# A change to a kernel

A Trainium2 kernel in Tile for eight cores. Each change is traced through the code before it is run; then its result is given, and at the end why.

## The inputs

From the reference program:

~~~python
kernel_name = 'mk_seq_preln_d1_jaxref_r4_0fe826'
_drawn_inputs = setup_float32
def setup_float32(seed: int=0):
    np.random.seed(seed)
    _w = jnp.asarray
    def _L0_attn_setup():
        import jax, jax.numpy as jnp
        import numpy as np
        N_HEADS = 16
        key = jax.random.key(0)
        ks = jax.random.split(key, 6)
        B, C, E = (2, 512, 256)
        s = 1.0 / np.sqrt(E)
        return {'x': jax.random.normal(ks[0], (B, C, E), jnp.float32), 'Wq': jax.random.normal(ks[1], (E, E), jnp.float32) * s, 'Wk': jax.random.normal(ks[2], (E, E), jnp.float32) * s, 'Wv': jax.random.normal(ks[3], (E, E), jnp.float32) * s, 'Wo': jax.random.normal(ks[4], (E, E), jnp.float32) * s, 'bo': jnp.zeros((E,), jnp.float32)}
    _L0_attn_in = _L0_attn_setup()
    def _L0_ffn_setup():
        import jax, jax.numpy as jnp
        import numpy as np
        BLOCK_SIZE = 32
        FP6_E2M3_MAX = 7.5
        def _build_fp6_e2m3_grid():
            vals = set()
            for bits in range(64):
                s = bits >> 5 & 1
                e = bits >> 3 & 3
                m = bits & 7
                v = m / 8.0 if e == 0 else (1.0 + m / 8.0) * 2.0 ** (e - 1)
                vals.add(-v if s else v)
            return np.array(sorted(vals), dtype=np.float32)
        _GRID = jnp.asarray(_build_fp6_e2m3_grid())
        def _nearest_on_grid(x, grid):
            idx = jnp.clip(jnp.searchsorted(grid, x), 0, grid.shape[0] - 1)
            idx_lo = jnp.maximum(idx - 1, 0)
            v_hi = grid[idx]
            v_lo = grid[idx_lo]
            return jnp.where(jnp.abs(x - v_lo) <= jnp.abs(x - v_hi), v_lo, v_hi)
        def _mx_quantize(t, eps=1e-30):
            rows, K = t.shape
            blocks = t.reshape(rows, K // BLOCK_SIZE, BLOCK_SIZE)
            scales = jnp.maximum(jnp.max(jnp.abs(blocks), axis=-1) / FP6_E2M3_MAX, eps)
            q = _nearest_on_grid(blocks / scales[..., None], _GRID)
            return (q, scales)
        key = jax.random.key(0)
        k1, k2, k3 = jax.random.split(key, 3)
        x = jax.random.normal(k1, (8, 2048, 256), dtype=jnp.float32)
        weight = jax.random.normal(k2, (256, 256), dtype=jnp.float32) * 0.02
        bias = jax.random.normal(k3, (256,), dtype=jnp.float32) * 0.02
        return {'x': x, 'weight': weight, 'bias': bias}
    _L0_ffn_in = _L0_ffn_setup()
    _d = {'L0_attn_x': _L0_attn_in['x'], 'L0_attn_Wq': _L0_attn_in['Wq'], 'L0_attn_Wk': _L0_attn_in['Wk'], 'L0_attn_Wv': _L0_attn_in['Wv'], 'L0_attn_Wo': _L0_attn_in['Wo'], 'L0_attn_bo': _L0_attn_in['bo'], 'L0_ffn_weight': _L0_ffn_in['weight'], 'L0_ffn_bias': _L0_ffn_in['bias']}
    _x0 = _d['L0_attn_x']
    _d['L0_attn_x'] = jax.random.normal(jax.random.fold_in(jax.random.key(0), 1), (4, 2048, 256), dtype=_x0.dtype)
    del _x0
    return _d
def setup_float32(seed=0):
    import zlib
    import numpy as np
    out = dict(_drawn_inputs(seed))
    spreads = {'L0_attn_bo': (0.0, 0.1)}
    factors = {'L0_ffn_bias': 2.938}
    for name, (base, spread) in spreads.items():
        noise = np.random.default_rng([zlib.crc32(name.encode()), seed]).standard_normal(out[name].shape)
        drawn = base * np.exp(spread * noise) if base else spread * noise
        out[name] = jnp.asarray(drawn.astype(out[name].dtype))
    for name, factor in factors.items():
        out[name] = (out[name] * factor).astype(out[name].dtype)
    return out
def setup_inputs():
    return {k: jnp.asarray(v).astype(jnp.bfloat16) for k, v in setup_float32(0).items()}
~~~

## The kernel

This version passes the check below.

~~~python
from concourse import mybir
import concourse.bass as bass
from concourse.kernels.custom_comms.mesh import tile_mesh_allgather_device
A = mybir.AluOpType
F = mybir.dt.float32
B = mybir.dt.bfloat16
I = mybir.dt.int32
AF = mybir.ActivationFunctionType
X = mybir.AxisListType.X
ET = mybir.EngineType
GROUPS = [list(range(8))]
NT = 16
EPS = 1e-5
VW = 18
CHUNKS = [[0, 1], [2, 3], [4, 5], [6], [7]]
LAG = 3
def input_shard_spec():
    return {"L0_attn_x": (("core_a", "core_b"), None, None)}
def kernel(tc, ins, outs):
    nc = tc.nc
    out = outs[0]
    x = ins["L0_attn_x"]
    wts = {n: ins["L0_attn_W" + n] for n in "qkvo"}
    wf, bo, bf = ins["L0_ffn_weight"], ins["L0_attn_bo"], ins["L0_ffn_bias"]
    with (
        tc.sbuf_pool(name="cst", bufs=1) as cp,
        tc.sbuf_pool(name="wk", bufs=2) as wp,
        tc.psum_pool(name="ps", bufs=1) as pp,
        tc.manual_schedule(engines={ET.PE, ET.Activation, ET.DVE}),
    ):
        xall = cp.tile([128, NT, 256], B, name="xall")
        xv = x[0].rearrange("(t r) e -> r t e", r=128)
        w = {n: cp.tile([128, 2, 256], B, name="w" + n) for n in "qkvo"}
        wfs = cp.tile([128, 2, 256], B, name="wfs")
        nc.sync.dma_start(out=xall[:, 0:2, :], in_=xv[:, 0:2, :])
        nc.scalar.dma_start(out=xall[:, 2:4, :], in_=xv[:, 2:4, :])
        nc.sync.dma_start(out=w["k"][:], in_=wts["k"].rearrange("(k p) n -> p k n", p=128))
        nc.scalar.dma_start(out=w["q"][:], in_=wts["q"].rearrange("(k p) n -> p k n", p=128))
        nc.sync.dma_start(out=xall[:, 4:8, :], in_=xv[:, 4:8, :])
        nc.scalar.dma_start(out=w["v"][:], in_=wts["v"].rearrange("(k p) n -> p k n", p=128))
        nc.sync.dma_start(out=w["o"][:], in_=wts["o"].rearrange("(k p) n -> p k n", p=128))
        nc.sync.dma_start(out=xall[:, 8:16, :], in_=xv[:, 8:16, :])
        nc.sync.dma_start(out=wfs[:], in_=wf.rearrange("(k p) n -> p k n", p=128))
        bo1 = cp.tile([1, 256], B, name="bo1")
        nc.sync.dma_start(out=bo1[:], in_=bo[:].rearrange("(o n) -> o n", o=1))
        bf1 = cp.tile([1, 256], B, name="bf1")
        nc.sync.dma_start(out=bf1[:], in_=bf[:].rearrange("(o n) -> o n", o=1))
        par = nc.sync.snap(nc.sync.partition_id() % 2)
        qoff = nc.tensor.snap(nc.tensor.partition_id() % 2 * 64)
        moff = nc.gpsimd.snap(nc.gpsimd.partition_id() % 2 * 64)
        xq = cp.tile([128, 8, 256], B, name="xq")
        xqv = x[0].rearrange("(u b h r) e -> b r h u e", b=2, h=2, r=64)
        for b in range(2):
            nc.sync.dma_start(out=xq[64 * b : 64 * b + 64, :, :], in_=xqv[b][:, bass.ds(par, 1), :, :])
        ident = cp.tile([128, 128], B, name="ident")
        nc.gpsimd.memset(ident[:], 0.0)
        nc.gpsimd.affine_select(out=ident[:], in_=ident[:], compare_op=A.not_equal, fill=1.0, base=0,
                                pattern=[[-1, 128]], channel_multiplier=1)
        pm = cp.tile([128, 2], F, name="pm")
        it = cp.tile([128, 1], I, name="it")
        nc.gpsimd.iota(it[:], pattern=[[0, 1]], base=0, channel_multiplier=1)
        nc.vector.tensor_scalar(it[:], it[:], 4, 1, op0=A.logical_shift_right, op1=A.bitwise_and)
        nc.vector.tensor_copy(pm[:, 1:2], it[:])
        nc.vector.tensor_scalar(pm[:, 0:1], pm[:, 1:2], -1.0, 1.0, op0=A.mult, op1=A.add)
        epsc = cp.tile([128, 1], F, name="epsc")
        nc.vector.memset(epsc[:], EPS)
        tri = cp.tile([128, 128], B, name="tri")
        nc.gpsimd.memset(tri[:], 1.0)
        nc.gpsimd.affine_select(out=tri[:], in_=tri[:], compare_op=A.is_ge, fill=0.0, base=0,
                                pattern=[[1, 128]], channel_multiplier=-1)
        mask = cp.tile([128, 64], B, name="mask")
        nc.gpsimd.tensor_copy(mask[:], tri[:, bass.ds(moff, 64)])
        ones = cp.tile([1, 128], B, name="ones")
        nc.gpsimd.memset(ones[:], 1.0)
        vaug = cp.tile([128, NT, 16, VW], B, name="vaug")
        nc.gpsimd.memset(vaug[:, 0:4, :, 16:18], 1.0)
        phs = []
        for i in range(6):
            ph = cp.tile([128, 2, 2, 2, 128], B, name=f"ph{i}")
            nc.gpsimd.memset(ph[:, :, :, :, 0:64], 0.0)
            phs.append(ph)
        nc.gpsimd.memset(vaug[:, 4:16, :, 16:18], 1.0)
        xnT = cp.tile([128, 2, NT * 128], B, name="xnT")
        kT = cp.tile([128, 2, NT * 128], B, name="kT")
        qT = cp.tile([128, 2, 2, 1024], B, name="qT")
        xT4 = xnT[:].rearrange("p e (t r) -> p e t r", r=128)
        def stats(g):
            st = wp.tile([128, 4, 6], F, name="st")
            mv = wp.tile([128, 4, 2], F, name="mv", bufs=3)
            for i in range(4):
                nc.vector.bn_stats(st[:, i], xall[:, 4 * g + i])
            for i in range(4):
                nc.vector.bn_aggr(mv[:, i], st[:, i])
            return mv
        def normed(g, mv, rs):
            xn = wp.tile([128, 4, 256], B, name="xn")
            for i in range(4):
                nc.vector.tensor_scalar(xn[:, i], xall[:, 4 * g + i], mv[:, i, 0:1], rs[:, i : i + 1],
                                        op0=A.subtract, op1=A.mult)
            return xn
        def transposed(g, xn):
            tp = pp.tile([128, 2, 512], B, name="tp", tag="m", bufs=1)
            for i in range(4):
                for e in range(2):
                    nc.tensor.transpose(tp[:, e, 128 * i : 128 * i + 128],
                                        xn[:, i, 128 * e : 128 * e + 128], ident[:])
            return tp
        def k_mm(g, m, ps):
            cs = slice(512 * g, 512 * g + 512)
            for e in range(2):
                nc.tensor.matmul(ps, lhsT=w["k"][:, e, 128 * m : 128 * m + 128], rhs=xnT[:, e, cs],
                                 start=e == 0, stop=e == 1)
        def q_mm(g, m, ps):
            for e in range(2):
                nc.tensor.matmul(ps, lhsT=w["q"][:, e, 128 * m : 128 * m + 128],
                                 rhs=xT4[:, e, 4 * g : 4 * g + 4, bass.ds(qoff, 64)], start=e == 0, stop=e == 1)
        def q_evac(g, hp, ms, ps):
            nc.vector.tensor_scalar(qT[:, hp, ms, 256 * g : 256 * g + 256], ps, pm[:, hp : hp + 1], None, op0=A.mult)
        def v_mm(g, t2, ps):
            for i in range(2):
                t = 4 * g + 2 * t2 + i
                for e in range(2):
                    nc.tensor.matmul(ps[:, i], lhsT=xnT[:, e, 128 * t : 128 * t + 128], rhs=w["v"][:, e],
                                     start=e == 0, stop=e == 1)
        def v_evac(g, t2, ps):
            t = 4 * g + 2 * t2
            nc.vector.tensor_copy(vaug[:, t : t + 2, :, 0:16], ps.rearrange("p t (h d) -> p t h d", d=16))
        def first_stage():
            cs = slice(0, 512)
            mv = stats(0)
            rs = wp.tile([128, 4], F, name="rs")
            nc.scalar.activation(rs[:], mv[:, :, 1], AF.Sqrt, bias=epsc[:])
            nc.vector.reciprocal(rs[:], rs[:])
            dummy = wp.tile([128, 1], F, name="dummy")
            nc.scalar.activation(dummy[:], epsc[:], AF.Exp)
            xn = normed(0, mv, rs)
            tp = transposed(0, xn)
            nc.vector.tensor_copy(xnT[:, 0, cs], tp[:, 0])
            nc.scalar.copy(xnT[:, 1, cs], tp[:, 1])
            psk = pp.tile([128, 2, 512], F, name="psk0", tag="s", bufs=3)
            psq = pp.tile([128, 2, 512], F, name="psq0", tag="s", bufs=3)
            k_mm(0, 0, psk[:, 0])
            q_mm(0, 0, psq[:, 0, 0:256])
            nc.scalar.copy(kT[:, 0, cs], psk[:, 0])
            k_mm(0, 1, psk[:, 1])
            q_mm(0, 1, psq[:, 1, 0:256])
            nc.scalar.copy(kT[:, 1, cs], psk[:, 1])
            mv1 = stats(1)
            q_evac(0, 0, 0, psq[:, 0, 0:256])
            vh, t = newton_start(mv1[:, :, 1], 4)
            rs1 = wp.tile([128, 4], F, name="rs")
            newton_end(rs1[:], vh, t, 4)
            q_evac(0, 1, 0, psq[:, 0, 0:256])
            q_evac(0, 0, 1, psq[:, 1, 0:256])
            q_evac(0, 1, 1, psq[:, 1, 0:256])
            return mv1, rs1
        def newton_start(var, n):
            vh = wp.tile([128, n], F, name=f"rs_v{n}")
            nc.vector.tensor_scalar(vh[:], var, 1.0, EPS, op0=A.mult, op1=A.add)
            t = wp.tile([128, n], I, name=f"rs_t{n}")
            nc.vector.tensor_single_scalar(t[:], vh[:].bitcast(I), 1, op=A.logical_shift_right)
            nc.vector.tensor_scalar(t[:], t[:], -1.0, 1597463007.0, op0=A.mult, op1=A.add)
            return vh, t
        def newton_end(y, vh, t, n):
            cur = t[:].bitcast(F)
            for i in range(2):
                a = wp.tile([128, n], F, name=f"rs_a{n}")
                nc.gpsimd.tensor_tensor(a[:], cur, cur, op=A.mult)
                nc.gpsimd.tensor_tensor(a[:], a[:], vh[:], op=A.mult)
                nc.gpsimd.tensor_scalar(a[:], a[:], -0.5, 1.5, op0=A.mult, op1=A.add)
                nc.gpsimd.tensor_tensor(y, cur, a[:], op=A.mult)
                cur = y
        def values(g):
            for t2 in range(2):
                ps = pp.tile([128, 2, 256], F, name="psv", tag="m", bufs=1)
                v_mm(g, t2, ps[:])
                yield 0, True, True
                v_evac(g, t2, ps[:])
        def stage_in(g, mv=None, rs=None):
            if mv is None:
                st = wp.tile([128, 4, 6], F, name="st")
                mv = wp.tile([128, 4, 2], F, name="mv", bufs=3)
                for i in range(4):
                    nc.vector.bn_stats(st[:, i], xall[:, 4 * g + i])
                    if i == 1:
                        yield 0, False, False
                for i in range(4):
                    nc.vector.bn_aggr(mv[:, i], st[:, i])
                rs = wp.tile([128, 4], F, name="rs")
                vh, t = newton_start(mv[:, :, 1], 4)
                newton_end(rs[:], vh, t, 4)
                yield 2500, False, False
            xn = normed(g, mv, rs)
            yield 0, True, False
            tp = transposed(g, xn)
            yield 0, True, True
            nc.vector.tensor_copy(xnT[:, :, 512 * g : 512 * g + 512], tp[:])
            for m in range(2):
                ps = pp.tile([128, 512], F, name="psk", tag="m", bufs=1)
                k_mm(g, m, ps[:])
                yield 0, True, True
                nc.vector.tensor_copy(kT[:, m, 512 * g : 512 * g + 512], ps[:])
            psq = pp.tile([128, 2, 256], F, name="psq", tag="m", bufs=1)
            for m in range(2):
                q_mm(g, m, psq[:, m])
            yield 0, True, True
            for hp in range(2):
                q_evac(g, hp, slice(0, 2), psq[:])
            scored.add(g)
            yield from values(g)
        scored = {0}
        def scales(v, rs75, tag):
            bm = wp.tile([128, 8], F, name=tag + "bm")
            nc.vector.tensor_reduce(bm[:], v.rearrange("p (b k) -> p b k", k=32), axis=X, op=A.max,
                                    apply_absolute_value=True)
            return bm
        def quantize(eng, v, bm, rs, rs75, xd, tag):
            sc = wp.tile([128, 8], F, name=tag + "sc")
            nc.vector.tensor_scalar(sc[:], bm[:], rs75, 1e-30, op0=A.mult, op1=A.max)
            ri = wp.tile([128, 8], F, name=tag + "ri")
            nc.vector.reciprocal(ri[:], sc[:])
            if rs is not None:
                nc.vector.tensor_scalar(ri[:], ri[:], rs, None, op0=A.mult)
            t = wp.tile([128, 256], F, name=tag + "t")
            nc.vector.tensor_tensor(t[:].rearrange("p (b k) -> p b k", k=32), v.rearrange("p (b k) -> p b k", k=32),
                                    ri[:].unsqueeze(2).broadcast_to([128, 8, 32]), op=A.mult)
            c = wp.tile([128, 256], F, name=tag + "c")
            nc.vector.tensor_single_scalar(c[:].bitcast(I), t[:].bitcast(I), 0x7F800000, op=A.bitwise_and)
            nc.vector.tensor_scalar(c[:], c[:], 1.0, 1.5 * 2.0**20, op0=A.max, op1=A.mult)
            u = wp.tile([128, 256], F, name=tag + "u")
            eng.tensor_tensor(u[:], t[:], c[:], op=A.add)
            eng.tensor_tensor(u[:], u[:], c[:], op=A.subtract)
            eng.tensor_tensor(xd.rearrange("p (b k) -> p b k", k=32), u[:].rearrange("p (b k) -> p b k", k=32),
                              sc[:].unsqueeze(2).broadcast_to([128, 8, 32]), op=A.mult)
        wdT = cp.tile([128, 2, 256], B, name="wdT")
        xres = cp.tile([128, 8, 256], F, name="xres")
        bfb = cp.tile([128, 256], F, name="bfb")
        def stage_w():
            ps = pp.tile([128, 2, 256], F, name="psb", tag="m", bufs=1)
            nc.tensor.matmul(ps[:, 0], lhsT=ones[:], rhs=bo1[:], start=True, stop=True)
            nc.tensor.matmul(ps[:, 1], lhsT=ones[:], rhs=bf1[:], start=True, stop=True)
            yield 0, True, True
            bob = cp.tile([128, 256], F, name="bob")
            nc.vector.tensor_copy(bob[:], ps[:, 0])
            nc.vector.tensor_copy(bfb[:], ps[:, 1])
            wvs = []
            for m in range(2):
                wv = wp.tile([128, 256], F, name="wv")
                nc.gpsimd.tensor_copy(wv[:], wfs[:, m])
                wvs.append(wv)
            nc.gpsimd.tensor_tensor(xres[:], xq[:], bob[:].unsqueeze(1).broadcast_to([128, 8, 256]), op=A.add)
            wds = []
            yield 1500, False, False
            for m in range(2):
                wd = wp.tile([128, 256], B, name="wd")
                quantize(nc.gpsimd, wvs[m][:], scales(wvs[m][:], None, "qw"), None, 1.0 / 7.5, wd[:], "qw")
                wds.append(wd)
                yield 2000, m == 1, False
            yield 4000, True, False
            for m in range(2):
                tp = pp.tile([128, 2, 128], B, name="tpw", tag="m", bufs=1)
                for e in range(2):
                    nc.tensor.transpose(tp[:, e], wds[m][:, 128 * e : 128 * e + 128], ident[:])
                yield 0, True, True
                nc.vector.tensor_copy(wdT[:, :, 128 * m : 128 * m + 128], tp[:])
        every = cp.tile([128, 8, 8, 256], B, name="every")
        ov = out.rearrange("n (u b h r) e -> u b r n h e", u=8, b=2, h=2, r=64)
        ctxs = [cp.tile([128, 256], B, name=f"ctxs{i}") for i in range(8)]
        def ctx_T(u, e, cT):
            tp = pp.tile([128, 128], B, name="tpc1", tag="m", bufs=1)
            nc.tensor.transpose(tp[:], ctxs[u][:, 128 * e : 128 * e + 128], ident[:])
            nc.vector.tensor_copy(cT[:, e], tp[:])
        def wo_mm(cT):
            ps = pp.tile([128, 256], F, name="pso", tag="m", bufs=1)
            for e in range(2):
                nc.tensor.matmul(ps[:], lhsT=cT[:, e], rhs=w["o"][:, e], start=e == 0, stop=e == 1)
            return ps
        def post_in(u, ps):
            x1 = wp.tile([128, 256], F, name="x1")
            nc.vector.tensor_tensor(x1[:], ps[:], xres[:, u], op=A.add)
            st = wp.tile([128, 6], F, name="st2")
            mv = wp.tile([128, 2], F, name="mv2")
            nc.vector.bn_stats(st[:], x1[:])
            nc.vector.bn_aggr(mv[:], st[:])
            return x1, mv
        def biased(x1):
            x1b = wp.tile([128, 256], F, name="x1b", bufs=3)
            nc.gpsimd.tensor_tensor(x1b[:], x1[:], bfb[:], op=A.add)
            return x1b
        def centred(x1, mv):
            xc = wp.tile([128, 256], F, name="xc")
            nc.vector.tensor_scalar(xc[:], x1[:], mv[:, 0:1], None, op0=A.subtract)
            return xc, scales(xc[:], None, "qx")
        def post_out(u, xd, x1b, tail):
            tp = pp.tile([128, 2, 128], B, name="tpx", tag="m", bufs=1)
            for e in range(2):
                nc.tensor.transpose(tp[:, e], xd[:, 128 * e : 128 * e + 128], ident[:])
            yield 0, True, True
            xT = wp.tile([128, 2, 128], B, name="xT")
            nc.vector.tensor_copy(xT[:], tp[:])
            ps = pp.tile([128, 256], F, name="psf", tag="m", bufs=1)
            for e in range(2):
                nc.tensor.matmul(ps[:], lhsT=xT[:, e], rhs=wdT[:, e], start=e == 0, stop=e == 1)
            yield 0, True, True
            mine = wp.tile([128, 256], B, name="mine")
            nc.vector.tensor_tensor(mine[:], ps[:], x1b[:], op=A.add)
            tile_mesh_allgather_device(tc, every[:, u], mine[:], "R p f -> S p R f", replica_groups=GROUPS)
            for b in range(2):
                for h in range(2):
                    eng = nc.sync if (b == 0 or not tail) else nc.scalar
                    eng.dma_start(out=ov[u, b][:, :, h, :],
                                  in_=every[64 * b : 64 * b + 64, u].rearrange("r (n h) e -> r n h e", h=2)[:, :, h, :])
        def post(u):
            cT = wp.tile([128, 2, 128], B, name="cT")
            tp = pp.tile([128, 2, 128], B, name="tpc", tag="m", bufs=1)
            for e in range(2):
                nc.tensor.transpose(tp[:, e], ctxs[u][:, 128 * e : 128 * e + 128], ident[:])
            yield 0, True, True
            nc.vector.tensor_copy(cT[:], tp[:])
            ps = wo_mm(cT)
            yield 0, True, True
            x1, mv = post_in(u, ps)
            rs = wp.tile([128, 2], F, name="rs2")
            vh, t = newton_start(mv[:, 1:2], 1)
            newton_end(rs[:, 0:1], vh, t, 1)
            nc.gpsimd.tensor_scalar(rs[:, 1:2], rs[:, 0:1], 1.0 / 7.5, 0.0, op0=A.mult, op1=A.add)
            x1b = biased(x1)
            xc, bm = centred(x1, mv)
            yield 2500, False, False
            xd = wp.tile([128, 256], B, name="xd")
            quantize(nc.gpsimd, xc[:], bm, rs[:, 0:1], rs[:, 1:2], xd[:], "qx")
            yield 4500, True, False
            yield from post_out(u, xd, x1b, False)
        cT_tail = cp.tile([128, 2, 128], B, name="cT_tail")
        def tail_a(u):
            ctx_T(u, 0, cT_tail)
            yield 0, True, False
        def tail_b(u):
            ctx_T(u, 1, cT_tail)
            x1, mv = post_in(u, wo_mm(cT_tail))
            x1b = biased(x1)
            rs = wp.tile([128, 2], F, name="rs2")
            nc.scalar.activation(rs[:, 0:1], mv[:, 1:2], AF.Sqrt, bias=epsc[:])
            xc, bm = centred(x1, mv)
            nc.vector.reciprocal(rs[:, 0:1], rs[:, 0:1])
            nc.vector.tensor_scalar(rs[:, 1:2], rs[:, 0:1], 1.0 / 7.5, None, op0=A.mult)
            xd = wp.tile([128, 256], B, name="xd")
            quantize(nc.vector, xc[:], bm, rs[:, 0:1], rs[:, 1:2], xd[:], "qx")
            yield from post_out(u, xd, x1b, True)
        rounds = []
        for c, qts in enumerate(CHUNKS):
            nq = len(qts)
            for m in range(2):
                hc = 128 * nq
                pieces = [("half", hc)]
                for hp in range(2):
                    full = []
                    for t in range(2 * qts[-1] + 1):
                        f = min(q for q in qts if 2 * q >= t)
                        full.append(("full", 128 * (qts[-1] + 1 - f), hp, t, f))
                    pieces += sorted(full, key=lambda s: -s[1] if nq > 1 else -s[3])
                if c == 0:
                    pieces = pieces[1:] + pieces[:1]
                cur = []
                n0 = len(rounds)
                for p in pieces + [None]:
                    if p is None or sum(q[1] for q in cur) + p[1] > 512:
                        rounds.append(dict(c=c, m=m, qts=qts, pieces=cur, cols=sum(q[1] for q in cur)))
                        cur = []
                    cur.append(p)
                rounds[n0]["first"] = True
                rounds[-1]["last"] = True
        phc = [0]
        def emit_S(rd):
            m, qts = rd["m"], rd["qts"]
            rd["S"] = [pp.tile([128, 2, 512], F, name="S", tag="s", bufs=3) for _ in range(2)]
            mm, col = [], 0
            for p in rd["pieces"]:
                if p[0] == "half":
                    for hp in range(2):
                        for q in qts:
                            mm.append((hp, 2 * q + 1, col, 128 * q + 64, 64))
                            col += 64
                else:
                    _, n, hp, t, f = p
                    mm.append((hp, t, col, 128 * f, n))
                    col += n
            for hp, t, col, q0, n in mm:
                for s in range(4):
                    nc.tensor.matmul(
                        rd["S"][s // 2][:, s % 2, col : col + n],
                        lhsT=kT[32 * s : 32 * s + 32, m, 128 * t : 128 * t + 128],
                        rhs=qT[32 * s : 32 * s + 32, hp, m, q0 : q0 + n],
                        start=True, stop=True, skip_group_check=True)
        def runs(rd):
            out, col = [], 0
            for p in rd["pieces"]:
                if p[0] == "half" or not out or out[-1][0] == "half":
                    out.append([p[0], col, 0])
                out[-1][2] += p[1]
                col += p[1]
            return out
        def emit_exp(rd):
            nq = len(rd["qts"])
            rd["P"], rd["H"] = [], []
            for pr in range(2):
                S = rd["S"][pr]
                rd["P"].append(wp.tile([128, 2, 512], B, name="P", bufs=10))
                for kind, c0, n in runs(rd):
                    if kind == "half":
                        rd["H"].append(phs[phc[0] % len(phs)])
                        phc[0] += 1
                        nc.scalar.activation(
                            rd["H"][pr][:, :, :, 0:nq, 64:128],
                            S[:, :, c0 : c0 + n].rearrange("p s (h q k) -> p s h q k", h=2, q=nq),
                            AF.Exp, scale=1.0 / 16.0)
                    else:
                        nc.scalar.activation(rd["P"][pr][:, :, c0 : c0 + n], S[:, :, c0 : c0 + n],
                                             AF.Exp, scale=1.0 / 16.0)
        def emit_masks(rd):
            eng = nc.vector if rd["c"] else nc.gpsimd
            nq = len(rd["qts"])
            for pr in range(2):
                col = 0
                for p in rd["pieces"]:
                    if p[0] == "half":
                        for s in range(2):
                            pv = rd["H"][pr][:, s, :, 0:nq, 64:128]
                            eng.tensor_tensor(
                                pv, pv, mask[:].unsqueeze(1).unsqueeze(1).broadcast_to([128, 2, nq, 64]), op=A.mult)
                    elif p[3] == 2 * p[4]:
                        pv = rd["P"][pr][:, :, col : col + 64]
                        eng.tensor_tensor(pv, pv, mask[:].unsqueeze(1).broadcast_to([128, 2, 64]), op=A.mult)
                    col += p[1]
        ctx_of = {}
        def emit_PV(rd):
            c, m, qts = rd["c"], rd["m"], rd["qts"]
            nq = len(qts)
            first, last = rd.get("first", False), rd.get("last", False)
            if first:
                ctx_of[0] = pp.tile([128, nq, 8, 17], F, name="ctx", tag="ctx", bufs=1)
            ctx = ctx_of[0]
            todo = []
            for s in range(4):
                col = 0
                for p in rd["pieces"]:
                    if p[0] == "half":
                        for hp in range(2):
                            for i, q in enumerate(qts):
                                todo.append((i, 2 * s + hp, 2 * q + 1, rd["H"][s // 2][:, s % 2, hp, i, :]))
                    else:
                        for k in range(p[1] // 128):
                            lhsT = rd["P"][s // 2][:, s % 2, col + 128 * k : col + 128 * k + 128]
                            todo.append((p[4] - qts[0] + k, 2 * s + p[2], p[3], lhsT))
                    col += p[1]
            for i, hh, t, lhsT in todo:
                nc.tensor.matmul(ctx[:, i, hh, :], lhsT=lhsT, rhs=vaug[:, t, 8 * m + hh, 0:17],
                                 start=first, stop=last, skip_group_check=True)
                first = False
            if last:
                ri = wp.tile([128, nq, 8], F, name="ri")
                nc.vector.reciprocal(ri[:], ctx[:, :, :, 16])
                for i, q in enumerate(qts):
                    nc.vector.tensor_tensor(
                        ctxs[q][:, 128 * m : 128 * m + 128].rearrange("p (h d) -> p h d", d=16), ctx[:, i, :, 0:16],
                        ri[:, i].unsqueeze(2).broadcast_to([128, 8, 16]), op=A.mult)
                if c == len(CHUNKS) - 1:
                    bg.append(Bg((tail_b if m else tail_a)(qts[0])))
                elif m == 1:
                    for q in qts:
                        bg.append(Bg(post(q)))
        class Bg:
            def __init__(self, gen):
                self.gen, self.ready, self.bank = gen, 0, True
        bg = []
        clock = [0.0]
        holder = [None]
        def step(item):
            try:
                delay, item.bank, hold = next(item.gen)
                item.ready = clock[0] + delay
                holder[0] = item if hold else (None if holder[0] is item else holder[0])
                return True
            except StopIteration:
                if holder[0] is item:
                    holder[0] = None
                bg.remove(item)
                return False
        def run_bg(steps):
            for _ in range(steps):
                for item in list(bg):
                    if item.ready <= clock[0] and (holder[0] in (None, item) or not item.bank):
                        step(item)
                        break
                else:
                    return
        mv1, rs1 = first_stage()
        stages = {0: Bg(values(0)), 1: Bg(stage_in(1, mv1, rs1)), 2: Bg(stage_in(2)), 3: Bg(stage_in(3))}
        for g in (1, 2, 3):
            stages[g].bank = False
        bg += [stages[1], stages[0]]
        at_start = {1: [stages[2], Bg(stage_w())], 2: [stages[3]]}
        def finish_holder(but):
            while holder[0] not in (None, but):
                step(holder[0])
        def pv(rd):
            item = stages.get(rd["c"])
            if item in bg:
                finish_holder(item)
                while step(item):
                    pass
            emit_PV(rd)
        for r, rd in enumerate(rounds):
            bg[0:0] = at_start.pop(rd["c"], [])
            item = stages.get(rd["c"])
            if item and rd["c"] not in scored:
                finish_holder(item)
                while rd["c"] not in scored:
                    step(item)
            emit_S(rd)
            emit_exp(rd)
            if r >= 2:
                emit_masks(rounds[r - 2])
            if r >= LAG:
                pv(rounds[r - LAG])
            clock[0] += 2 * (2 * rd["cols"] * 0.833 + 60)
            run_bg(1 if rd["c"] and any(i in bg for i in stages.values()) else 2)
        while len(bg):
            clock[0] += 1e6
            run_bg(1)
        for rd in rounds[-2:]:
            emit_masks(rd)
        for rd in rounds[-LAG:]:
            emit_PV(rd)
        while bg:
            clock[0] += 1e6
            run_bg(1)
~~~

## The check

Each version is built for the chip and then run in the instruction-level simulator with its race detector on. The run must end, and the outputs must be finite and agree with the reference within bounds. A version can fail by a data race, a semaphore race, a deadlock, NaN or inf, wrong values, a read of memory that it has not written, or a refusal by the build. The simulator fills memory that was never written with NaN and refuses most reads of bytes that still belong to an earlier tile. Tile gives a tile its slot at its first write; tiles of one tag take their slots in the order in which the code first writes them, while other ready work may be reordered; a deadlock over slots is found when the kernel is built.

## Change 1, to the kernel above

~~~diff
--- before.py
+++ after.py
@@ -486,10 +486,13 @@
                     holder[0] = None
                 bg.remove(item)
                 return False
-        def run_bg(steps):
+        def run_bg(steps, again):
+            done = []
             for _ in range(steps):
                 for item in list(bg):
-                    if item.ready <= clock[0] and (holder[0] in (None, item) or not item.bank):
+                    if (item.ready <= clock[0] and (holder[0] in (None, item) or not item.bank)
+                            and (again or item not in done)):
+                        done.append(item)
                         step(item)
                         break
                 else:
@@ -524,14 +527,14 @@
             if r >= LAG:
                 pv(rounds[r - LAG])
             clock[0] += 2 * (2 * rd["cols"] * 0.833 + 60)
-            run_bg(1 if rd["c"] and any(i in bg for i in stages.values()) else 2)
+            run_bg(2, rd["c"] == 0)
         while len(bg):
             clock[0] += 1e6
-            run_bg(1)
+            run_bg(1, True)
         for rd in rounds[-2:]:
             emit_masks(rd)
         for rd in rounds[-LAG:]:
             emit_PV(rd)
         while bg:
             clock[0] += 1e6
-            run_bg(1)
+            run_bg(1, True)
~~~

### Trace

1. The diff, in order.
 - Hunk 1: `run_bg(steps, again)` keeps a `done` list. With `again` false, one item may take only one step per call.
 - Hunk 2: the main-loop call becomes `run_bg(2, rd["c"] == 0)`. Before, it was one step per round while any stage item was in `bg` and `c > 0`, else two. The last two calls pass `again=True` with one step.
 - No tile, tag, semaphore or shape changes. What changes is the program order in which the generators write and read tag `m` (one buffer), the `wk` tags, `xres`, `bfb` and `wdT`.

2. Can two items now hold the single `m` bank? An item with `item.bank` true steps only when `holder[0] in (None, item)`. Steps with bank false are the stats and normed parts of `stage_in`, the two quantize steps of `stage_w`, and the quantize step of `post`. None of them writes a tag `m` tile. `done` only forbids steps, so the exclusion still holds.

3. Rounds per chunk.
 - Chunk 0: 512, 512, 256 columns per m, so rounds 0 to 5.
 - Chunk 1: the half (256) plus, per hp, five pieces of 256 and two of 128, 3328 columns per m. Greedy packing gives seven rounds, the last of 256 columns. These are rounds 6 to 12 and 13 to 19; rounds 12 and 19 have 256 columns.
 - The clock adds 2*(2*512*0.833+60) = 1826 for a full round and 973 for a 256-column one.

4. Chunk 0 is unchanged, because `again` is true and steps is 2 as before. Stage 1 steps in rounds 0 to 2. At round 3 `pv` runs `finish_holder` and drains stage 1 and `values(0)`. So `bg` is empty when `at_start.pop(1)` puts in `[stages[2], stage_w]` at round 6.

5. Which order must `stage_w` and the posts keep? `post_in` reads `xres` and `biased` reads `bfb`; both are written in the second step of `stage_w`. `post_out` runs `nc.tensor.matmul(ps[:], lhsT=xT[:, e], rhs=wdT[:, e], ...)`. `wdT` is written only by `nc.vector.tensor_copy(wdT[:, :, 128 * m : 128 * m + 128], tp[:])` in the last steps of `stage_w`. No test like `scored` guards the posts; list order, `ready` and the bank's holder decide. So chunk 1 is run by hand.

6. Rounds 6 to 10, two distinct items per round.
 - r6: stage 2 does its first half of stats; `stage_w` does the bias matmuls and holds.
 - r7: stage 2 does the rest of its stats and yields 2500; `stage_w` emits `bob`, `bfb`, `xres`, frees the bank, yields 1500.
 - r8: `pv(rounds[5])` appends post(0) and post(1). Stage 2 is not ready (1826 < 2500). `stage_w` quantizes m=0, yields 2000; post(0) does its ctx transposes and holds.
 - r9: stage 2 does `normed`, bank true. `stage_w` is not ready (1826 < 2000). Post(0) does `wo_mm`, holds.
 - r10: stage 2 is blocked by post(0). `stage_w` quantizes m=1 and yields `2000, m == 1, False`, so it now needs the bank. Post(0) does `post_in`, `biased`, `centred`, frees the bank, yields 2500. `xres` and `bfb` were emitted at r7, so these reads are covered.

7. Rounds 11 to 17.
 - r11: stage 2 takes the bank with `transposed`. Post(0) is not ready; `stage_w` and post(1) are blocked.
 - r12: stage 2 does K m=0. Post(0) has 1826+973 = 2799 ≥ 2500 and its bank flag is false, so it quantizes and yields `4500, True, False`.
 - r13: K m=1. r14: Q. r15: Q evacuation, `scored`, first V matmuls. r16: second V matmuls. Each yield holds, so `stage_w` stays blocked, as does post(0) even when ready at r15 (3*1826 = 5478 ≥ 4500).
 - r17: stage 2 evacuates and ends; the holder is cleared. The second step goes to `stage_w`, first in the list: it only reaches `yield 4000, True, False`. No `wdT` write has been emitted.

8. Rounds 18 and 19. The next `stage_w` step needs 4000 more.
 - r18: 1826 < 4000, so `stage_w` is passed over. Post(0) is ready and the bank is free: it starts `post_out`, transposes `xd` and holds. Post(1) is blocked.
 - r19: 1826+973 = 2799 < 4000, so `stage_w` is again not ready. Post(0), the holder, copies `xT` and emits the `psf` matmul on `wdT[:, 0]` and `wdT[:, 1]`.
 At that point neither transpose pair of `wds` nor either copy into `wdT` has been emitted. Stage 3 enters only at round 20, so no forced `finish_holder` comes between.

9. Could something still put the write first? PE and DVE stand in `tc.manual_schedule`, so code order is their order. Tile derives dependencies from access history, so the later copies become writes after this read. `wdT` has no other writer, and its slot would be given only at the later first write. The read is of bytes never written under that name.

10. Remaining places: `xc` and `rs2` (two buffers) live from a post's third step to its fourth. Third steps of two posts are at least two full rounds apart and earlier posts come first in the list, so three are not live together. `x1b` has three buffers. The final drains step the first eligible item each time, and `tail_a` and `tail_b` come later. No slot cycle is seen earlier than the finding.

11. Weighing: the fault in step 8 follows from fixed Python arithmetic, so it occurs on every schedule. The forecast is a read of `wdT` before any write, met in post(0) at round 19. If the simulator let it through, NaN would follow in the output, but the unwritten read is met first.

Verdict before the run: it reads memory that it has not written, or goes out of bounds (chance of passing: 4 in 100).

### Result

The version read memory that it had not written, or went out of bounds.

~~~text
concourse.bass_interp.WorkerFailure: Worker process crashed during simulation: 1 (exit code 1), 2 (exit code 1), 3 (exit code 1), 4 (exit code 1), 5 (exit code 1), 6 (exit code 1), 7 (exit code 1), 8 (exit code 1)
Worker 1 raised RuntimeError: Attempt to read data for sbuf tensor wdT_171 (id: 32) accessed memory that's uninitialized
(The other workers' errors are in this exception's `raised`, and on stderr.)
~~~

## Trying a fix

Step 8 found this: the uninitialized `wdT_171` that worker 1 reports is `wdT`, read by post(0)'s `psf` matmul in round 19 before `stage_w` writes it. Posts need a gate like `scored`, placed before `post_out`; `tail_b` already follows the drain.

~~~diff
--- before.py
+++ after.py
@@ -264,4 +264,5 @@
                 yield 0, True, True
                 nc.vector.tensor_copy(wdT[:, :, 128 * m : 128 * m + 128], tp[:])
+            scored.add("w")
         every = cp.tile([128, 8, 8, 256], B, name="every")
         ov = out.rearrange("n (u b h r) e -> u b r n h e", u=8, b=2, h=2, r=64)
@@ -331,4 +332,6 @@
             quantize(nc.gpsimd, xc[:], bm, rs[:, 0:1], rs[:, 1:2], xd[:], "qx")
             yield 4500, True, False
+            while "w" not in scored:
+                yield 0, True, False
             yield from post_out(u, xd, x1b, False)
         cT_tail = cp.tile([128, 2, 128], B, name="cT_tail")
~~~

Post(0) waits at round 18 without holding the bank, and post(1) starts. `stage_w` precedes the posts in `bg`, emits its transposes in rounds 21 and 22 and ends in round 23; post(0) starts `post_out` in round 30. The new risk is a third live `xd` in two buffers, but post(2) starts only in round 34, after post(0) and post(1) finish. No endless wait or slot cycle appears; an unseen ordering fault remains possible. Chance of passing: 91 in 100.

The patched version passed the check.

The pass shows that no second fault stopped this check; the patched version was not run on a chip. The patch cures the fault: both `wdT` copies are emitted before any `psf` matmul, and the rule of two distinct items stays. Post(0) gives up its early `post_out` and spends a round 18 step on the test. Stepping `stage_w` to its end before `post_out`, as `pv` does for stages, is another way, which was not run.

## Why change 1 failed

The code requires that the emitted order put the writes of `wdT` before its reads. Before the change, a hand trace puts `stage_w`'s 4000 yield and post(0)'s 4500 yield both in round 31; the shorter delay and the earlier place in `bg` put the copies first. A chip would be harmed: post(0) would multiply by whatever bytes lay there.

The trace in hindsight. Step 8 decided it, resting on steps 6 and 7, which hold by the code. The failing run settles step 9's doubt: nothing put a `wdT` write first. Step 10's "at least two full rounds apart" is false: by the same arithmetic the third steps of post(4) and post(5) fall in rounds 47 and 49, and round 48 has only 384 columns. The 3225 between them still exceeds the 2500 wait, so post(4) quantizes first and the step's conclusion stands. The same two rounds come out for the patched version, which passed. Read as placing `tail_a` after the final drains, step 10 is false there too: `pv(rounds[63])` appends it in round 66, inside the main loop. It still follows every post in `bg`, and `tail_b` does come after the first drain, so nothing in the verdict rests on this. Steps 10 and 11 name no second fault, and that run met none.

To carry over. When a change alters how many steps interleaved generators take, and a producer and its reader are kept in order only by list position and delays, replay the scheduler by hand until the first read and check that every write which that read needs was emitted before it.
